# A change to a kernel

A Trainium2 kernel in raw Bass. Each change is traced through the code before it is run; then its result is given, and at the end why.

## The inputs

From the reference program:

~~~python
kernel_name = 'mk_audio_tower_d1_tok_audfeat512_r4_f71301'
~~~

The reference program's inputs, by name, type and shape:

~~~text
x: float32 [64, 750, 64]
L0_tok_weight: float32 [128, 192]
L0_tok_bias: float32 [1, 128]
L0_attn_f_in_proj: float32 [512, 128]
L0_attn_f_conv_w: float32 [256, 4]
L0_attn_f_conv_b: float32 [256]
L0_attn_f_x_proj: float32 [40, 256]
L0_attn_f_dt_w: float32 [256, 8]
L0_attn_f_dt_b: float32 [256]
L0_attn_f_A_log: float32 [256, 16]
L0_attn_f_Dv: float32 [256]
L0_attn_f_out_proj: float32 [128, 256]
L0_attn_b_in_proj: float32 [512, 128]
L0_attn_b_conv_w: float32 [256, 4]
L0_attn_b_conv_b: float32 [256]
L0_attn_b_x_proj: float32 [40, 256]
L0_attn_b_dt_w: float32 [256, 8]
L0_attn_b_dt_b: float32 [256]
L0_attn_b_A_log: float32 [256, 16]
L0_attn_b_Dv: float32 [256]
L0_attn_b_out_proj: float32 [128, 256]
L0_attn_ln_g: float32 [128]
L0_attn_ln_b: float32 [128]
L0_ffn_W: float32 [7, 160, 160]
L0_ffn_b: float32 [7, 160]
~~~

## The kernel

This version passes the check below.

~~~python
from contextlib import ExitStack
import concourse.bass as bass
from concourse import mybir
F32 = mybir.dt.float32
BF16 = mybir.dt.bfloat16
ALU = mybir.AluOpType
ACT = mybir.ActivationFunctionType
SEQS, T, DM = 64, 250, 128
K2 = 96
DI, NS, RANK = 256, 16, 8
TAPS = 4
SC = 2
TC = SC * T
NCH = SEQS // SC
PHASES = 2 * NCH
TP, NT = 125, 4
PAD = TAPS - 1
TW = T + 2 * PAD
PAIRS = NS // 2
UNITS = 2 * PAIRS
TOTAL = PHASES * UNITS
RING = 5
HRING = 5
CRING = 3
WRING = 3
XR = 3 * 2 * NS + RANK
DT0 = 3 * 2 * NS
BANK = 512
UC = BANK + TC
EPS = 1e-5
EXP_SET = 6
SOFTPLUS_SET = 24
DA_AHEAD = 3
LAG = 3
CONV, GATES, XPROJ, BT, SPLIT1, Y0, SPLIT2, Y1, DT, U0, U1, UT0, UT1 = 0, 4, 5, 6, 6, 6, 7, 8, 9, 11, 12, 13, 14
TURN, TAIL0, TAIL1, TOKENS = 10, 11, 14, 15
STATS_Z, POW_Z, NORM_Z = 1, 3, 8
ADD_Z, STATS_Q, POW_Q, NORM_Q = 0, 1, 3, 5
RESIDUAL, STATS_OUT, POW_OUT, NORM_OUT, STORE = 6, 8, 9, 11, 12
W_ACT = {2: [(-2, 4), (-1, 4)], 4: [(0, 2), (1, 2), (2, 2), (3, 2)], 6: [(6, 3), (7, 3), (8, 2)], 7: [(10, 2), (11, 3), (12, 3)]}
W_POOL = {}
TURNED = sorted(list(W_ACT) + list(W_POOL))
def w_ops(table, m, k):
    found = []
    for r in sorted(table):
        for phase, at in ((m, k), (m + 1, k - UNITS)):
            done = 0
            for step, count in table[r]:
                if step == at and phase < PHASES:
                    found += [(phase, r, n) for n in range(done, done + count)]
                done += count
    return found
def w_before(table):
    found = []
    for r in sorted(table):
        done = 0
        for step, count in table[r]:
            if step < 0:
                found += [(0, r, n) for n in range(done, done + count)]
            done += count
    return found
def w_index(m, r):
    return m * len(TURNED) + TURNED.index(r)
def w_count(table, m, r):
    return m * len(table) + sorted(table).index(r) + 1
def b_products(n):
    m, k = divmod(n, UNITS)
    here = [j for j in range(k + 1) if j // 2 not in TURNED]
    return m * 2 * (PAIRS - len(TURNED)) + len(here)
def front_jobs(m):
    ends = [("y", m - 2, 0), ("y", m - 2, 1), ("dt", m, 0)] if m > 1 else [("dt", m, 0)]
    return ([("conv", m, 0), ("conv", m, 1), ("gate", m, 0), ("gate", m, 1), ("xproj", m, 0), ("bt", m, 0),
             ("split", m, 1), ends[0], ("split", m, 2), *ends[1:], ("dt", m, 1)],
            [("ut", m, 0), ("ut", m, 1)])
def all_jobs():
    early, ends = front_jobs(0)
    jobs = [("tokens", 0, 0), ("turn", 0, 0)] + early + ends + [("tokens", 1, 0)]
    for m in range(PHASES):
        i, d = divmod(m, 2)
        early, ends = front_jobs(m + 1) if m + 1 < PHASES else ([("y", m - 1, 0), ("y", m - 1, 1)], [])
        jobs += early
        jobs += [("turn", i + 1, 0)] if d == 0 and i + 1 < NCH else []
        jobs += [("tail", i - 1, 0)] if d == 0 and i > 0 else []
        jobs += ends
        jobs += [("tail", i - 1, 1)] if d == 0 and i > 0 else []
        jobs += [("tokens", i + 2, 0)] if d == 1 and i + 2 < NCH else []
    return jobs + [("y", PHASES - 1, 0), ("y", PHASES - 1, 1), ("tail", NCH - 1, 0), ("tail", NCH - 1, 1)]
JOB = {j: n for n, j in enumerate(all_jobs())}
def bank_of(*j):
    return JOB[j] % 2
def filled_at(*j):
    return JOB[j] + 1
def drained_at(*j):
    return JOB[j] // 2 + 1
def audio_tower_kernel(nc, x_t, tok_w, tok_b, dirs, ln_g, ln_b, eye, eye3, minus_eye, out):
    with ExitStack() as ctx:
        def sb(name, shape, dt=F32):
            return ctx.enter_context(nc.sbuf_tensor(name, shape, dt))
        def sem(name):
            return ctx.enter_context(nc.semaphore(name))
        tokw = sb("tokw", [K2 + 1, 2, DM])
        lng = sb("lng", [TP, DM])
        lnb = sb("lnb", [TP, DM])
        ident = sb("ident", [128, 128])
        eyes = sb("eyes", [K2, 32])
        minus32 = sb("minus32", [K2, 2, K2])
        pick = sb("pick", [K2, NS, 128], BF16)
        minus = sb("minus", [K2, 2, K2], BF16)
        inw = [sb(f"inw{d}", [128, DI]) for d in range(2)]
        convw = [sb(f"convw{d}", [128, TAPS, DI]) for d in range(2)]
        convb = sb("convb", [128, 2, 2])
        xpw = sb("xpw", [128, 2, 2, XR])
        dtw = sb("dtw", [XR, 2, DI])
        dtb = sb("dtb", [128, 2, 2])
        a_neg = sb("a_neg", [128, 2, 2, NS])
        dskip = sb("dskip", [128, 2, 2])
        skipw = sb("skipw", [128, 2, 2, 128])
        outw = sb("outw", [128, 2, 2, DM])
        half = sb("half", [TP, NT])
        xin = sb("xin", [K2 + 1, 2, TC])
        h0 = [sb(f"h0{j}", [TP, NT, DM]) for j in range(3)]
        z = [sb(f"z{j}", [TP, NT, DM]) for j in range(3)]
        zt = sb("zt", [128, SC, TW])
        stats = sb("stats", [TP, 3, NT, 6])
        meanvar = sb("meanvar", [TP, 3, NT, 2])
        minus_mean = sb("minus_mean", [TP, 3, NT])
        vareps = sb("vareps", [TP, 3, NT])
        rstd = sb("rstd", [TP, 3, NT])
        shift = sb("shift", [TP, 3, NT])
        gain = sb("gain", [TP, NT])
        xc = [sb(f"xc{j}", [128, 2, TC]) for j in range(3)]
        gate = [sb(f"gate{j}", [128, 2, TC]) for j in range(3)]
        delta = [sb(f"delta{j}", [128, 2, TC]) for j in range(2)]
        u = [sb(f"u{j}", [128, 2, TC]) for j in range(2)]
        ut = [sb(f"ut{j}", [TP, NT, DI]) for j in range(2)]
        bt = [sb(f"bt{j}", [TP, NT, NS]) for j in range(2)]
        w = [sb(f"w{j}", [TP, 2, NT, DI]) for j in range(WRING)]
        parts = [sb(f"parts{j}", [K2, TC], BF16) for j in range(2)]
        c_all = sb("c_all", [128, CRING, 2, TC])
        cwb = c_all[:].rearrange("p j n t -> p (j n t)")[:, 0:2 * TAPS * DI].rearrange("p (d k e) -> p d k e", d=2, k=TAPS)
        yts = [sb(f"yts{db}", [TP, NT * 128]) for db in range(2)]
        yg = [sb(f"yg{d}", [128, 2, TC]) for d in range(2)]
        dbl = sb("dbl", [XR, TC])
        da = [sb(f"da{j}", [128, UC]) for j in range(RING)]
        h = [sb(f"hc{j}", [128, 2 * BANK]) for j in range(HRING)]
        s = sb("s", [TP, NT, DM])
        out_sb = sb("out_sb", [TP, NT, DM])
        c_rows = [nc.dram_tensor(f"c_rows{j}", (NS, TC), F32, kind="Internal").ap() for j in range(2)]
        g_ps = [ctx.enter_context(nc.psum_tensor(f"g_ps{j}", [128, 2 * BANK], F32)) for j in range(2)]
        y_ps = [ctx.enter_context(nc.psum_tensor(f"y_ps{j}", [128, BANK], F32)) for j in range(2)]
        m_ps = [ctx.enter_context(nc.psum_tensor(f"m_ps{j}", [128, BANK], F32)) for j in range(2)]
        loaded = sem("loaded")
        setup_dve = sem("setup_dve")
        setup_act = sem("setup_act")
        setup_pool = sem("setup_pool")
        x_loaded = sem("x_loaded")
        c_written = sem("c_written")
        c_ready = [sem(f"c_ready{j}") for j in range(CRING)]
        job_filled = sem("job_filled")
        drained = [sem(f"drained{j}") for j in range(2)]
        ln_step = [sem(f"ln_step{n}") for n in range(3)]
        ln_pow = [sem(f"ln_pow{n}") for n in range(3)]
        ln_ready = [sem(f"ln_ready{n}") for n in range(3)]
        z_ready = sem("z_ready")
        u_ready = sem("u_ready")
        w_act = sem("w_act")
        w_pool = sem("w_pool")
        b_filled = sem("b_filled")
        dbx_ready = sem("dbx_ready")
        da_ready = sem("da_ready")
        scanned = sem("scanned")
        hc_ready = sem("hc_ready")
        summed = sem("summed")
        yt_ready = sem("yt_ready")
        s_ready = sem("s_ready")
        q_ready = sem("q_ready")
        h1_step = sem("h1_step")
        h1_ready = sem("h1_ready")
        out_ready = sem("out_ready")
        out_stored = sem("out_stored")
        block = ctx.enter_context(nc.Block())
        out_v = out.rearrange("(c j p) n -> c p j n", j=NT, p=TP)
        x_v = x_t.rearrange("h p (c t) -> c p h t", t=TC)
        xiw = [h[d][:, 0:DI] for d in range(2)]
        loads = [(tokw[0:K2], tok_w.rearrange("h p n -> p h n")), (tokw[K2:K2 + 1, 1, :], tok_b),
                 (lng[:], ln_g.partition_broadcast(TP)), (lnb[:], ln_b.partition_broadcast(TP)),
                 (ident[:], eye), (eyes[:], eye3), (minus32[:], minus_eye)]
        for d, (in_w, conv_w, conv_b, xproj_w, dt_w, dt_b, a_log, d_skip, out_w) in enumerate(dirs):
            loads += [(xiw[d], in_w[:, 0:DI]), (inw[d][:], in_w[:, DI:2 * DI]), (cwb[:, d], conv_w.partition_broadcast(128)), (convb[:, d], conv_b),
                      (xpw[:, d], xproj_w), (dtw[DT0:XR, d], dt_w), (dtb[:, d], dt_b), (a_neg[:, d], a_log),
                      (dskip[:, d], d_skip), (outw[:, d], out_w)]
        LOADED = 16 * len(loads)
        SETUP_DVE = 1 + RING + 2 + 1 + 2 + 2 * TAPS + 1 + 4
        def states(tile):
            return tile[:, 0:TC], tile[:, BANK:UC]
        def paired(tile):
            return tile[:, 0:2 * BANK].rearrange("p (n t) -> p n t", n=2)[:, :, 0:TC]
        def wait_drained(eng, *j):
            eng.wait_ge(drained[bank_of(*j)], drained_at(*j))
        @block.sync
        def _(sp):
            sp.dma_start(xin[0:K2], x_v[0]).then_inc(x_loaded, 16)
            for dst, src in loads:
                sp.dma_start(dst, src).then_inc(loaded, 16)
            def fetch(c):
                sp.wait_ge(job_filled, filled_at("tokens", c - 1, 0))
                sp.dma_start(xin[0:K2], x_v[c]).then_inc(x_loaded, 16)
            def store(c):
                sp.wait_ge(out_ready, c + 1)
                sp.dma_start(out_v[c], out_sb[:]).then_inc(out_stored, 16)
            def write_c(m):
                wait_drained(sp, "xproj", m, 0)
                if m > 1:
                    sp.wait_ge(hc_ready, UNITS * (m - 1))
                sp.dma_start(c_rows[m % 2], dbl[NS:2 * NS, :]).then_inc(c_written, 16)
            def spread_c(pair):
                m, r = divmod(pair, PAIRS)
                if r == 0:
                    sp.wait_ge(c_written, 16 * (m + 1))
                if pair >= CRING:
                    sp.wait_ge(hc_ready, 2 * (pair - CRING) + 2)
                rows = c_rows[m % 2][2 * r:2 * r + 2, :]
                sp.dma_start(c_all[:, pair % CRING], rows.partition_broadcast(128)).then_inc(c_ready[pair % CRING], 16)
            fetch(1)
            write_c(0)
            fetch(2)
            sp.wait_ge(setup_dve, SETUP_DVE)
            for pair in range(CRING):
                spread_c(pair)
            for m in range(PHASES):
                i, d = divmod(m, 2)
                for k in range(UNITS):
                    if k == STORE and d == 1 and i > 0:
                        store(i - 1)
                    if k == XPROJ + 1 and m + 1 < PHASES:
                        write_c(m + 1)
                    pair = (UNITS * m + k - 3) // 2 + CRING
                    if k % 2 == 1 and CRING <= pair < PHASES * PAIRS:
                        spread_c(pair)
                    if k == UNITS - 1 and d == 1 and i + 3 < NCH:
                        fetch(i + 3)
            store(NCH - 1)
            sp.wait_ge(out_stored, 16 * NCH)
        @block.tensor
        def _(pe):
            pe.wait_ge(loaded, LOADED)
            def bank(*j):
                if JOB[j] >= 2:
                    pe.wait_ge(drained[bank_of(*j)], drained_at(*j) - 1)
                return m_ps[bank_of(*j)]
            def turned(dst, src, rows, first=True, last=True):
                return pe.matmul(dst, src, ident[0:rows, 0:rows], start=first, stop=last, is_transpose=True,
                                 skip_group_check=True)
            def tokens(c):
                pe.wait_ge(x_loaded, 16 * (c + 1))
                m = bank("tokens", c, 0)
                for j in range(NT):
                    for half_k in range(2):
                        rows = K2 + half_k
                        mm = pe.matmul(m[0:TP, j * DM:(j + 1) * DM], xin[0:rows, half_k, j * TP:(j + 1) * TP],
                                       tokw[0:rows, half_k, :], start=half_k == 0, stop=half_k == 1)
                mm.then_inc(job_filled, 1)
            def turn(c):
                pe.wait_ge(z_ready, c + 1)
                m = bank("turn", c, 0)
                for j in range(NT):
                    mm = pe.transpose(m[:, j * TP:(j + 1) * TP], z[c % 3][:, j, :], ident[0:TP, 0:TP])
                mm.then_inc(job_filled, 1)
            def columns(m):
                return m[:, 0:TC].rearrange("p (s t) -> p s t", s=SC)
            def conv(p, db, part):
                d = p % 2
                if part == 0:
                    wait_drained(pe, "turn", p // 2, 0)
                m = bank("conv", p, db)
                for k in range(2 * part, 2 * part + 2):
                    moving = zt[:, :, k:k + T] if d == 0 else zt[:, :, TW - 1 - k:TW - 1 - k - T:-1]
                    mm = pe.matmul(columns(m), convw[d][:, k, db * 128:(db + 1) * 128], moving,
                                   start=k == 0, stop=k == TAPS - 1)
                if part == 1:
                    mm.then_inc(job_filled, 1)
            def gates(p, db):
                d = p % 2
                m = bank("gate", p, db)
                moving = zt[:, :, PAD:PAD + T] if d == 0 else zt[:, :, PAD + T - 1:PAD - 1:-1]
                pe.matmul(columns(m), inw[d][:, db * 128:(db + 1) * 128], moving,
                          start=True, stop=True).then_inc(job_filled, 1)
            def xproj(p):
                m = bank("xproj", p, 0)
                for db in range(2):
                    wait_drained(pe, "conv", p, db)
                    mm = pe.matmul(m[0:XR, 0:TC], xpw[:, p % 2, db, :], xc[p % 3][:, db, :],
                                   start=db == 0, stop=db == 1)
                mm.then_inc(job_filled, 1)
            def split(p, n):
                m = bank("split", p, n)
                pe.matmul(m[0:K2, 0:TC], minus[:, n - 1, :], parts[p % 2][:], start=False, stop=True,
                          skip_group_check=True).then_inc(job_filled, 1)
            def dt_proj(p, db):
                wait_drained(pe, "xproj", p, 0)
                m = bank("dt", p, db)
                pe.matmul(m[:, 0:TC], dtw[DT0:XR, p % 2, db * 128:(db + 1) * 128], dbl[DT0:XR, :],
                          start=True, stop=True).then_inc(job_filled, 1)
            def turn_b(p):
                wait_drained(pe, "xproj", p, 0)
                m = bank("bt", p, 0)
                for j in range(NT):
                    mm = turned(m[0:TP, j * NS:(j + 1) * NS], dbl[0:NS, j * TP:(j + 1) * TP], NS)
                mm.then_inc(job_filled, 1)
            def turn_u(p, db):
                pe.wait_ge(u_ready, 2 * p + db + 1)
                m = bank("ut", p, db)
                for j in range(NT):
                    mm = turned(m[0:TP, j * 128:(j + 1) * 128], u[p % 2][:, db, j * TP:(j + 1) * TP], 128)
                mm.then_inc(job_filled, 1)
            def y_back(p, db):
                m = bank("y", p, db)
                pe.matmul(m[:, 0:TC], skipw[:, p % 2, db, :], xc[p % 3][:, db, :], start=True, stop=False,
                          skip_group_check=True)
                pe.wait_ge(yt_ready, 2 * p + db + 1)
                for j in range(NT):
                    mm = turned(m[:, j * TP:(j + 1) * TP], yts[db][:, j * 128:(j + 1) * 128], TP, first=False,
                                last=j == NT - 1)
                mm.then_inc(job_filled, 1)
            def out_proj(c, part):
                for n in range(4):
                    wait_drained(pe, "y", 2 * c + n // 2, n % 2)
                m = bank("tail", c, part)
                for j in range(2):
                    at = (2 * part + j) * TP
                    for n in range(4):
                        mm = pe.matmul(m[0:TP, j * DM:(j + 1) * DM], yg[n // 2][:, n % 2, at:at + TP],
                                       outw[:, n // 2, n % 2, :], start=n == 0, stop=n == 3)
                mm.then_inc(job_filled, 1)
            def fill_g(n):
                p, k = divmod(n, UNITS)
                r, db = divmod(k, 2)
                if n >= 2:
                    pe.wait_ge(scanned, n - 1)
                g = g_ps[n % 2]
                if r in TURNED:
                    if r in W_ACT:
                        pe.wait_ge(w_act, w_count(W_ACT, p, r))
                    else:
                        pe.wait_ge(w_pool, w_count(W_POOL, p, r))
                    src = w[w_index(p, r) % WRING]
                    for e in range(2):
                        for j in range(NT):
                            at = e * BANK + j * TP
                            mm = turned(g[:, at:at + TP], src[:, e, j, db * 128:(db + 1) * 128], TP)
                    mm.then_inc(b_filled, 1)
                else:
                    if k <= 1:
                        wait_drained(pe, "split", p, 2)
                    pe.matmul(g[:, 0:TC], pick[:, 2 * r, :], parts[p % 2][:], start=True, stop=True)
                    pe.matmul(g[:, BANK:UC], pick[:, 2 * r + 1, :], parts[p % 2][:],
                              start=True, stop=True).then_inc(b_filled, 1)
            def add_up(n):
                p, k = divmod(n, UNITS)
                r, db = divmod(k, 2)
                if r == 0 and p > 0:
                    pe.wait_ge(yt_ready, 2 * (p - 1) + db + 1)
                pe.wait_ge(hc_ready, n + 1)
                for e in range(2):
                    for j in range(NT):
                        mm = turned(y_ps[db][0:TP, j * 128:(j + 1) * 128], states(h[n % HRING])[e][:, j * TP:(j + 1) * TP], 128,
                                    first=r == 0 and e == 0 and j == 0, last=r == PAIRS - 1 and e == 1)
                mm.then_inc(summed, 1)
            pe.wait_ge(setup_dve, SETUP_DVE)
            tokens(0)
            turn(0)
            for db in range(2):
                conv(0, db, 0)
                conv(0, db, 1)
            gates(0, 0)
            gates(0, 1)
            xproj(0)
            turn_b(0)
            split(0, 1)
            dt_proj(0, 0)
            split(0, 2)
            dt_proj(0, 1)
            turn_u(0, 0)
            turn_u(0, 1)
            tokens(1)
            fill_g(0)
            for m in range(PHASES):
                i, d = divmod(m, 2)
                front, more = m + 1 < PHASES, d == 0 and i + 1 < NCH
                for k in range(UNITS):
                    n = UNITS * m + k
                    if n + 1 < TOTAL:
                        fill_g(n + 1)
                    if front:
                        if CONV <= k < CONV + 4:
                            conv(m + 1, (k - CONV) // 2, (k - CONV) % 2)
                        if k == GATES:
                            gates(m + 1, 0)
                            gates(m + 1, 1)
                        if k == XPROJ:
                            xproj(m + 1)
                        if k == BT:
                            turn_b(m + 1)
                        if k == SPLIT1:
                            split(m + 1, 1)
                    if m > 0 and k == Y0:
                        y_back(m - 1, 0)
                    if m == 0 and k == Y0:
                        dt_proj(1, 0)
                    if front and k == SPLIT2:
                        split(m + 1, 2)
                    if m > 0 and k == Y1:
                        y_back(m - 1, 1)
                    if front and k == DT:
                        if m > 0:
                            dt_proj(m + 1, 0)
                        dt_proj(m + 1, 1)
                    if more and k == TURN:
                        turn(i + 1)
                    if d == 0 and i > 0 and k == TAIL0:
                        out_proj(i - 1, 0)
                    if front:
                        if k == UT0:
                            turn_u(m + 1, 0)
                        if k == UT1:
                            turn_u(m + 1, 1)
                    if d == 0 and i > 0 and k == TAIL1:
                        out_proj(i - 1, 1)
                    if d == 1 and i + 2 < NCH and k == TOKENS:
                        tokens(i + 2)
                    if n >= LAG:
                        add_up(n - LAG)
            for n in range(TOTAL - LAG, TOTAL):
                add_up(n)
            y_back(PHASES - 1, 0)
            y_back(PHASES - 1, 1)
            out_proj(NCH - 1, 0)
            out_proj(NCH - 1, 1)
        @block.scalar
        def _(act):
            act.wait_ge(loaded, LOADED)
            act.activation(a_neg[:], a_neg[:], ACT.Exp).then_inc(setup_act, 1)
            def bank(*j):
                act.wait_ge(job_filled, filled_at(*j))
                return m_ps[bank_of(*j)]
            def tokens(c):
                if c >= 3:
                    act.wait_ge(h1_ready, c - 2)
                m = bank("tokens", c, 0)
                act.activation(h0[c % 3][:].rearrange("p j n -> p (j n)"), m[0:TP, :],
                               ACT.Copy).then_inc(drained[bank_of("tokens", c, 0)], 1)
            def norm_z(c):
                act.wait_ge(ln_ready[0], c + 1)
                if c >= 3:
                    act.wait_ge(s_ready, c - 2)
                for j in range(NT):
                    op = act.activation(z[c % 3][:, j, :], h0[c % 3][:, j, :], ACT.Identity,
                                        bias=shift[:, 0, j:j + 1],
                                        scale=rstd[:, 0, j:j + 1])
                op.then_inc(z_ready, 1)
            def zt_copy(c):
                m = bank("turn", c, 0)
                act.activation(zt[:, :, PAD:PAD + T], m[:, 0:TC].rearrange("p (s t) -> p s t", s=SC),
                               ACT.Copy).then_inc(drained[bank_of("turn", c, 0)], 1)
            def silus(p):
                d = p % 2
                if p >= 3:
                    act.wait_ge(job_filled, filled_at("y", p - 3, 1))
                    act.wait_ge(u_ready, 2 * (p - 3) + 2)
                for db in range(2):
                    m = bank("conv", p, db)
                    act.activation(xc[p % 3][:, db, :], m[:, 0:TC], ACT.Silu,
                                   bias=convb[:, d, db:db + 1]).then_inc(drained[bank_of("conv", p, db)], 1)
            def gates(p, db):
                if p >= 3:
                    wait_drained(act, "y", p - 3, db)
                m = bank("gate", p, db)
                act.activation(gate[p % 3][:, db, :], m[:, 0:TC],
                               ACT.Silu).then_inc(drained[bank_of("gate", p, db)], 1)
            def xproj(p):
                if p > 0:
                    act.wait_ge(job_filled, filled_at("bt", p - 1, 0))
                    act.wait_ge(c_written, 16 * p)
                if p > 1:
                    act.wait_ge(b_filled, UNITS * (p - 1))
                m = bank("xproj", p, 0)
                act.activation(dbl[:], m[0:XR, 0:TC], ACT.Copy)
                act.activation(parts[p % 2][:], m[0:K2, 0:TC],
                               ACT.Copy).then_inc(drained[bank_of("xproj", p, 0)], 1)
            def split(p, n):
                m = bank("split", p, n)
                act.activation(parts[p % 2][:], m[0:K2, 0:TC], ACT.Copy).then_inc(drained[bank_of("split", p, n)], 1)
            def softplus(p, db):
                if p > 1:
                    act.wait_ge(u_ready, 2 * (p - 2) + db + 1)
                m = bank("dt", p, db)
                act.activation(delta[p % 2][:, db, :], m[:, 0:TC], ACT.Softplus,
                               bias=dtb[:, p % 2, db:db + 1]).then_inc(drained[bank_of("dt", p, db)], 1)
            def bt_copy(p):
                if p > 1 and W_POOL:
                    act.wait_ge(w_pool, len(W_POOL) * (p - 1))
                m = bank("bt", p, 0)
                act.activation(bt[p % 2][:].rearrange("p j n -> p (j n)"), m[0:TP, 0:NT * NS],
                               ACT.Copy).then_inc(drained[bank_of("bt", p, 0)], 1)
            def ut_copy(p, db):
                m = bank("ut", p, db)
                act.activation(ut[p % 2][:, :, db * 128:(db + 1) * 128],
                               m[0:TP, :].rearrange("p (j e) -> p j e", j=NT),
                               ACT.Copy).then_inc(drained[bank_of("ut", p, db)], 1)
            def make_w(p, r, n):
                e, j = divmod(n, NT)
                if n == 0:
                    wait_drained(act, "bt", p, 0)
                    wait_drained(act, "ut", p, 1)
                    if w_index(p, r) >= WRING:
                        q, v = divmod(w_index(p, r) - WRING, len(TURNED))
                        act.wait_ge(b_filled, UNITS * q + 2 * TURNED[v] + 2)
                op = act.activation(w[w_index(p, r) % WRING][:, e, j, :], ut[p % 2][:, j, :], ACT.Copy,
                                    scale=bt[p % 2][:, j, 2 * r + e:2 * r + e + 1])
                if n == 2 * NT - 1:
                    op.then_inc(w_act, 1)
            def yt_copy(p, db):
                act.wait_ge(summed, UNITS * p + UNITS - 1 + db)
                if p > 0:
                    act.wait_ge(job_filled, filled_at("y", p - 1, db))
                act.activation(yts[db][:], y_ps[db][0:TP, :], ACT.Copy).then_inc(yt_ready, 1)
            def out_half(c, part):
                if c > 0:
                    act.wait_ge(out_ready, c)
                m = bank("tail", c, part)
                act.activation(s[:, 2 * part:2 * part + 2, :].rearrange("p j n -> p (j n)"), m[0:TP, 0:2 * DM],
                               ACT.Copy, scale=0.5).then_inc(drained[bank_of("tail", c, part)], 1)
            def norm_q(c):
                act.wait_ge(ln_ready[1], c + 1)
                for j in range(NT):
                    op = act.activation(s[:, j, :], s[:, j, :], ACT.Identity, bias=shift[:, 1, j:j + 1],
                                        scale=rstd[:, 1, j:j + 1])
                op.then_inc(q_ready, 1)
            def norm_out(c):
                if c > 0:
                    act.wait_ge(out_stored, 16 * c)
                act.wait_ge(ln_ready[2], c + 1)
                for j in range(NT):
                    op = act.activation(out_sb[:, j, :], s[:, j, :], ACT.Identity, bias=shift[:, 2, j:j + 1],
                                        scale=gain[:, j:j + 1])
                op.then_inc(out_ready, 1)
            def load_set(which):
                act.add_instruction(mybir.InstLoadActFuncSet(name=nc.get_next_instruction_name(),
                                                             act_func_set_id=which, ins=[], outs=[]))
            def decay(n):
                p, k = divmod(n, UNITS)
                r, db = divmod(k, 2)
                if r == 0:
                    wait_drained(act, "dt", p, db)
                if n >= RING:
                    act.wait_ge(scanned, n - (RING - 1))
                steps = delta[p % 2][:, db, :].rearrange("p (s t) -> p s t", s=SC)[:, :, 1:T]
                for j in range(2):
                    op = act.activation(states(da[n % RING])[j].rearrange("p (s t) -> p s t", s=SC)[:, :, 1:T], steps, ACT.Exp,
                                        scale=a_neg[:, p % 2, db, 2 * r + j:2 * r + j + 1])
                op.then_inc(da_ready, 1)
            act.wait_ge(setup_dve, SETUP_DVE)
            tokens(0)
            norm_z(0)
            zt_copy(0)
            silus(0)
            gates(0, 0)
            gates(0, 1)
            xproj(0)
            bt_copy(0)
            split(0, 1)
            load_set(SOFTPLUS_SET)
            softplus(0, 0)
            split(0, 2)
            softplus(0, 1)
            load_set(EXP_SET)
            for n in range(DA_AHEAD):
                decay(n)
            ut_copy(0, 0)
            ut_copy(0, 1)
            tokens(1)
            for op in w_before(W_ACT):
                make_w(*op)
            for m in range(PHASES):
                i, d = divmod(m, 2)
                front, more = m + 1 < PHASES, d == 0 and i + 1 < NCH
                for k in range(UNITS):
                    n = UNITS * m + k
                    if n + DA_AHEAD < TOTAL:
                        decay(n + DA_AHEAD)
                    if m > 0 and k in (LAG - 1, LAG):
                        yt_copy(m - 1, k - LAG + 1)
                    if front:
                        if k == GATES:
                            silus(m + 1)
                            gates(m + 1, 0)
                            gates(m + 1, 1)
                            load_set(EXP_SET)
                        if k == XPROJ:
                            xproj(m + 1)
                        if k == BT:
                            bt_copy(m + 1)
                        if k == SPLIT1:
                            split(m + 1, 1)
                        if k == SPLIT2:
                            split(m + 1, 2)
                        if k == DT:
                            load_set(SOFTPLUS_SET)
                            softplus(m + 1, 0)
                            softplus(m + 1, 1)
                            load_set(EXP_SET)
                    if more and k == NORM_Z:
                        norm_z(i + 1)
                    if more and k == TURN:
                        zt_copy(i + 1)
                    if d == 0 and i > 0 and k == TAIL0:
                        out_half(i - 1, 0)
                    if front:
                        if k == UT0:
                            ut_copy(m + 1, 0)
                        if k == UT1:
                            ut_copy(m + 1, 1)
                    if d == 0 and i > 0 and k == TAIL1:
                        out_half(i - 1, 1)
                    for op in w_ops(W_ACT, m, k):
                        make_w(*op)
                    if d == 1 and i + 2 < NCH and k == TOKENS:
                        tokens(i + 2)
                    if d == 1 and i > 0:
                        if k == NORM_Q:
                            norm_q(i - 1)
                        if k == NORM_OUT:
                            norm_out(i - 1)
            yt_copy(PHASES - 1, 0)
            yt_copy(PHASES - 1, 1)
            out_half(NCH - 1, 0)
            out_half(NCH - 1, 1)
            norm_q(NCH - 1)
            norm_out(NCH - 1)
        @block.gpsimd
        def _(pool):
            pool.memset(half[:], -0.5).then_inc(setup_pool, 1)
            pool.wait_ge(loaded, LOADED)
            def spread(row):
                return row[:].unsqueeze(1).broadcast_to([TP, NT, DM])
            def power(n, c):
                pool.wait_ge(ln_step[n], 2 * c + 2)
                pool.tensor_scalar(minus_mean[:, n, :], meanvar[:, n, :, 0], -1.0, None, ALU.mult)
                pool.tensor_scalar(vareps[:, n, :], meanvar[:, n, :, 1], EPS, None, ALU.add).then_inc(ln_pow[n], 1)
                pool.wait_ge(ln_pow[n], 2 * c + 1)
                pool.tensor_tensor(rstd[:, n, :], vareps[:, n, :], half[:], ALU.pow).then_inc(ln_pow[n], 1)
                pool.wait_ge(ln_pow[n], 2 * c + 2)
                if n == 2:
                    pool.tensor_scalar(gain[:], rstd[:, n, :], 1.0, None, ALU.add)
                pool.tensor_tensor(shift[:, n, :], minus_mean[:, n, :], rstd[:, n, :],
                                   ALU.mult).then_inc(ln_ready[n], 1)
            def make_u(p, db):
                wait_drained(pool, "dt", p, db)
                if p > 1:
                    pool.wait_ge(dbx_ready, b_products(UNITS * (p - 1) - 1))
                    pool.wait_ge(job_filled, filled_at("ut", p - 2, db))
                pool.tensor_tensor(u[p % 2][:, db, :], delta[p % 2][:, db, :], xc[p % 3][:, db, :],
                                   ALU.mult).then_inc(u_ready, 1)
            def make_w(p, r, n):
                e, j = divmod(n, NT)
                if n == 0:
                    wait_drained(pool, "bt", p, 0)
                    wait_drained(pool, "ut", p, 0)
                    wait_drained(pool, "ut", p, 1)
                    if w_index(p, r) >= WRING:
                        q, v = divmod(w_index(p, r) - WRING, len(TURNED))
                        pool.wait_ge(b_filled, UNITS * q + 2 * TURNED[v] + 2)
                op = pool.tensor_scalar(w[w_index(p, r) % WRING][:, e, j, :], ut[p % 2][:, j, :],
                                        bt[p % 2][:, j, 2 * r + e:2 * r + e + 1], None, ALU.mult)
                if n == 2 * NT - 1:
                    op.then_inc(w_pool, 1)
            def times_c(n):
                pair = n // 2
                pool.wait_ge(c_ready[pair % CRING], 16 * (pair // CRING + 1))
                pool.wait_ge(scanned, n + 1)
                hc = paired(h[n % HRING])
                pool.tensor_tensor(hc, hc, c_all[:, pair % CRING], ALU.mult).then_inc(hc_ready, 1)
            def add_z(c):
                wait_drained(pool, "tail", c, 0)
                wait_drained(pool, "tail", c, 1)
                pool.tensor_tensor(s[:], s[:], z[c % 3][:], ALU.add).then_inc(s_ready, 1)
            def residual(c):
                pool.wait_ge(q_ready, c + 1)
                pool.tensor_tensor(s[:], s[:], spread(lng), ALU.mult).then_inc(h1_step, 1)
                pool.wait_ge(h1_step, 2 * c + 1)
                pool.tensor_tensor(s[:], s[:], spread(lnb), ALU.add).then_inc(h1_step, 1)
                pool.wait_ge(h1_step, 2 * c + 2)
                pool.tensor_tensor(s[:], s[:], h0[c % 3][:], ALU.add).then_inc(h1_ready, 1)
            pool.wait_ge(setup_pool, 1)
            power(0, 0)
            make_u(0, 0)
            make_u(0, 1)
            for op in w_before(W_POOL):
                make_w(*op)
            for m in range(PHASES):
                i, d = divmod(m, 2)
                front, more = m + 1 < PHASES, d == 0 and i + 1 < NCH
                for k in range(UNITS):
                    n = UNITS * m + k
                    if n > 0:
                        times_c(n - 1)
                    for op in w_ops(W_POOL, m, k):
                        make_w(*op)
                    if front and k == U0:
                        make_u(m + 1, 0)
                    if front and k == U1:
                        make_u(m + 1, 1)
                    if more and k == POW_Z:
                        power(0, i + 1)
                    if i > 0:
                        if d == 1 and k == ADD_Z:
                            add_z(i - 1)
                        if d == 1 and k == POW_Q:
                            power(1, i - 1)
                        if d == 1 and k == RESIDUAL:
                            residual(i - 1)
                        if d == 1 and k == POW_OUT:
                            power(2, i - 1)
            times_c(TOTAL - 1)
            add_z(NCH - 1)
            power(1, NCH - 1)
            residual(NCH - 1)
            power(2, NCH - 1)
        @block.vector
        def _(dve):
            dve.memset(zt[:], 0.0).then_inc(setup_dve, 1)
            for j in range(RING):
                dve.memset(da[j][:], 0.0).then_inc(setup_dve, 1)
            for j in range(2):
                dve.memset(g_ps[j][:, TC:BANK], 0.0).then_inc(setup_dve, 1)
            dve.memset(xin[K2:K2 + 1, :, :], 1.0).then_inc(setup_dve, 1)
            dve.wait_ge(loaded, LOADED)
            dve.tensor_copy(pick[:], eyes[:, 0:NS].unsqueeze(2).broadcast_to([K2, NS, 128])).then_inc(setup_dve, 1)
            dve.tensor_copy(minus[:], minus32[:]).then_inc(setup_dve, 1)
            for d in range(2):
                for k in range(TAPS):
                    dve.tensor_tensor(convw[d][:, k, :], xiw[d], cwb[:, d, k, :],
                                      ALU.mult).then_inc(setup_dve, 1)
                for db in range(2):
                    dve.tensor_scalar(skipw[:, d, db, :], ident[:], dskip[:, d, db:db + 1], None,
                                      ALU.mult).then_inc(setup_dve, 1)
            dve.wait_ge(setup_act, 1)
            dve.tensor_scalar(a_neg[:], a_neg[:], -1.0, None, ALU.mult).then_inc(setup_dve, 1)
            def statistics(n, src, c):
                for j in range(NT):
                    op = dve.bn_stats(stats[:, n, j, :], src[:, j, :])
                op.then_inc(ln_step[n], 1)
                dve.wait_ge(ln_step[n], 2 * c + 1)
                for j in range(NT):
                    op = dve.bn_aggr(meanvar[:, n, j, :], stats[:, n, j, :])
                op.then_inc(ln_step[n], 1)
            def times_b(n):
                p, k = divmod(n, UNITS)
                r, db = divmod(k, 2)
                dve.wait_ge(u_ready, 2 * p + db + 1)
                dve.wait_ge(b_filled, n + 1)
                g = paired(g_ps[n % 2])
                dve.tensor_tensor(g, u[p % 2][:, db, :].unsqueeze(1).broadcast_to([128, 2, TC]), g,
                                  ALU.mult).then_inc(dbx_ready, 1)
            def scan(n):
                p, k = divmod(n, UNITS)
                dve.wait_ge(da_ready, n + 1)
                if n >= HRING:
                    dve.wait_ge(summed, n - (HRING - 1))
                if k // 2 in TURNED:
                    dve.wait_ge(b_filled, n + 1)
                else:
                    dve.wait_ge(dbx_ready, b_products(n))
                dve.tensor_tensor_scan(h[n % HRING][:, 0:UC], da[n % RING][:], g_ps[n % 2][:, 0:UC], 0.0,
                                       ALU.mult, ALU.add).then_inc(scanned, 1)
            def gated(p, db):
                d = p % 2
                wait_drained(dve, "gate", p, db)
                dve.wait_ge(job_filled, filled_at("y", p, db))
                if p > 1:
                    dve.wait_ge(job_filled, filled_at("tail", p // 2 - 1, 1))
                dst = yg[d][:, db, :].rearrange("p (s t) -> p s t", s=SC)
                dst = dst if d == 0 else dst[:, :, ::-1]
                y = m_ps[bank_of("y", p, db)][:, 0:TC]
                dve.tensor_tensor(dst, gate[p % 3][:, db, :].rearrange("p (s t) -> p s t", s=SC),
                                  y.rearrange("p (s t) -> p s t", s=SC),
                                  ALU.mult).then_inc(drained[bank_of("y", p, db)], 1)
            wait_drained(dve, "tokens", 0, 0)
            statistics(0, h0[0], 0)
            for m in range(PHASES):
                i, d = divmod(m, 2)
                more = d == 0 and i + 1 < NCH
                for k in range(UNITS):
                    n = UNITS * m + k
                    if m > 0 and k in (Y0 + 1, Y1 + 1):
                        gated(m - 1, 0 if k == Y0 + 1 else 1)
                    if (k // 2) not in TURNED:
                        times_b(n)
                    scan(n)
                    if more and k == STATS_Z:
                        wait_drained(dve, "tokens", i + 1, 0)
                        dve.wait_ge(z_ready, i + 1)
                        statistics(0, h0[(i + 1) % 3], i + 1)
                    if i > 0 and d == 1 and k == STATS_Q:
                        dve.wait_ge(s_ready, i)
                        if i > 1:
                            dve.wait_ge(q_ready, i - 1)
                        statistics(1, s, i - 1)
                    if i > 0 and d == 1 and k == STATS_OUT:
                        dve.wait_ge(h1_ready, i)
                        if i > 1:
                            dve.wait_ge(out_ready, i - 1)
                        statistics(2, s, i - 1)
            gated(PHASES - 1, 0)
            gated(PHASES - 1, 1)
            for n, ready in ((1, s_ready), (2, h1_ready)):
                dve.wait_ge(ready, NCH)
                dve.wait_ge((q_ready, out_ready)[n - 1], NCH - 1)
                statistics(n, s, NCH - 1)
def kernel(x, L0_tok_weight, L0_tok_bias, L0_attn_ln_g, L0_attn_ln_b, L0_ffn_W, L0_ffn_b, **attn):
    import numpy as np
    import concourse.bacc as bacc
    from concourse.bass_utils import run_bass_kernel_spmd
    nc = bacc.Bacc("TRN2", target_bir_lowering=False, num_devices=1)
    arrays = {}
    def given(name, a):
        arrays[name] = np.ascontiguousarray(a)
        return nc.dram_tensor(name, arrays[name].shape, mybir.dt.from_np(arrays[name].dtype), kind="ExternalInput").ap()
    def halves(a):
        return np.moveaxis(np.asarray(a).reshape(2, 128, *np.asarray(a).shape[1:]), 0, 1)
    tokens = np.asarray(x).reshape(SEQS * T, 2 * K2)
    x_t = given("x_t", tokens.T.reshape(2, K2, SEQS * T))
    tok_w = given("tok_w", np.asarray(L0_tok_weight).T.reshape(2, K2, DM))
    tok_b = given("tok_b", np.asarray(L0_tok_bias).reshape(1, DM))
    dirs = []
    for d in "fb":
        w = {k[len("L0_attn_f_"):]: np.asarray(v) for k, v in attn.items() if k.startswith(f"L0_attn_{d}_")}
        dt_rows, bc_rows = w["x_proj"][:RANK], w["x_proj"][RANK:]
        rows = np.concatenate([bc_rows, bc_rows, bc_rows, dt_rows])
        dirs.append((given(f"{d}_in_w", w["in_proj"].T), given(f"{d}_conv_w", w["conv_w"].T),
                     given(f"{d}_conv_b", halves(w["conv_b"])), given(f"{d}_xproj_w", halves(rows.T)),
                     given(f"{d}_dt_w", w["dt_w"].T), given(f"{d}_dt_b", halves(w["dt_b"])),
                     given(f"{d}_a_log", halves(w["A_log"])), given(f"{d}_d_skip", halves(w["Dv"])),
                     given(f"{d}_out_w", halves(w["out_proj"].T))))
    ln_g, ln_b = given("ln_g", L0_attn_ln_g), given("ln_b", L0_attn_ln_b)
    eye = given("eye", np.eye(128, dtype=np.float32))
    eye3 = given("eye3", np.tile(np.eye(32, dtype=np.float32), (3, 1)))
    minus = np.zeros((K2, 2, K2), np.float32)
    for n in range(2):
        for row in range(32 * (n + 1), K2):
            minus[row, n, row] = -1.0
    minus_eye = given("minus_eye", minus)
    out = nc.dram_tensor("out", (SEQS * T, DM), F32, kind="ExternalOutput").ap()
    audio_tower_kernel(nc, x_t, tok_w, tok_b, dirs, ln_g, ln_b, eye, eye3, minus_eye, out)
    r = run_bass_kernel_spmd(nc, [arrays], core_ids=[0])
    return r.results[0]["out"].reshape(SEQS, T, DM)
~~~

## The check

Each version is built for the chip and then run in the instruction-level simulator with its race detector on. The run must end, and the outputs must be finite and agree with the reference within bounds. A version can fail by a data race, a semaphore race, a deadlock, NaN or inf, wrong values, a read of memory that it has not written, or a refusal by the build. The simulator fills memory that was never written with NaN and refuses most reads of bytes that still belong to an earlier tile. The race detector takes semaphore waits and drains, with what follows from them, as order. Queue order serves between TensorE's matmuls and transposes, except in the row-tile case below; on another engine it does not order a compute instruction's write after an earlier compute instruction's read, whatever the distance. It also counts as data races, when nothing orders them, two engines on one PSUM bank and 32-partition quadrant, reads included; two matmuls from different row tiles of one tiling mode into one bank and quadrant; and two Pool instructions in which different Q7 cores both read or both write the same 16 partitions, the cores being counted from each operand's start partition. A wait on an engine's compute instruction covers its earlier compute instructions. Most reads of SBUF or PSUM bytes last written under another tensor's name are refused, padding included.

## Change 1, to the kernel above

~~~diff
--- before.py
+++ after.py
@@ -37,7 +37,7 @@
 STATS_Z, POW_Z, NORM_Z = 1, 3, 8
 ADD_Z, STATS_Q, POW_Q, NORM_Q = 0, 1, 3, 5
 RESIDUAL, STATS_OUT, POW_OUT, NORM_OUT, STORE = 6, 8, 9, 11, 12
-W_ACT = {2: [(-2, 4), (-1, 4)], 4: [(0, 2), (1, 2), (2, 2), (3, 2)], 6: [(6, 3), (7, 3), (8, 2)], 7: [(10, 2), (11, 3), (12, 3)]}
+W_ACT = {3: [(0, 2), (1, 2), (2, 2), (3, 2)], 5: [(5, 2), (6, 2), (7, 2), (8, 2)], 7: [(10, 2), (11, 2), (12, 2), (13, 2)]}
 W_POOL = {}
 TURNED = sorted(list(W_ACT) + list(W_POOL))
 def w_ops(table, m, k):
~~~

### Trace

1. The diff has one hunk, the `W_ACT` table.
   - Keys 2, 4, 6, 7 become 3, 5, 7, and the steps at -2 and -1 vanish.
   - Directly or through `TURNED` it touches `w_ops`, `w_before`, `w_index`, `w_count`, `b_products`, the `w` ring (WRING = 3), semaphores `w_act`, `b_filled` and `dbx_ready`, and the choice between the pick path and the turned path in `fill_g`, `times_b` and `scan`.

2. Counts per pair: r=3 has 2+2+2+2 = 8 at steps 0..3, r=5 has 8 at 5..8, and r=7 has 8 at 10..13. `make_w` increments at `n == 2 * NT - 1`, which is n=7, so each pair gives one increment. `w_count(W_ACT, p, r)` is 3p+1, 3p+2 and 3p+3, made in that order on ACT. `w_before` returns an empty list, and nothing else needed its entries, since unit 4 (r=2) is now a pick product.

3. `b_products`: there are 10 per phase.
   - For n=5: j=0..5, giving 6.
   - For n=8: j=0..5 and 8, giving 7.
   - For n=13: 6 plus 8, 9, 12, 13, giving 10.
   - DVE issues `times_b` for the same k, so `dbx_ready` reaches each value just before the `scan` that waits for it. In `make_u(2, db)` the wait is `b_products(15)` = 10, the last product of phase 0.

4. Ring reuse: `w_index` = 3m + v, so a slot equals v. For (1,3) the index is 3, q=0, v=0, and the wait is `b_filled` >= 2*3+2 = 8, which is units 0..7 filled. Both readers of w[0], units 6 and 7, are covered. For (1,7): index 5, q=0, v=2, and the wait is 16, covering units 14 and 15. Overwriting is guarded.

5. Are the sources ready? At m=0, k=0 ACT runs `make_w(0,3,0)`, which waits for "bt" and for "ut" db=1. Both copies were issued by ACT in the prologue, and the waits are on their completion increments. The waits on the later ut copy cover the earlier one. Pick columns 2r and 2r+1 for r=2, 4, 6 are at most 13, inside NS=16; `parts[0]` stays until `xproj(2)`, which waits for `b_filled` >= 16.

6. Does each `w` arrive before PE blocks on it? PE at iteration k issues `fill_g(n + 1)` first.
   - r=3: unit 6 is filled at PE k=5, and ACT finishes at k=3. ACT at k=3 waits for `scanned` >= 2 in `decay(6)`, and its `yt_copy` and front work do not apply there for m=0. This resolves.
   - r=5: unit 10 is filled at PE k=9, and ACT finishes at its k=8. ACT k=4..8 needs conv, gate, xproj, bt and split jobs that PE issues at k<=7. None of those lies behind `fill_g(10)`, so this also resolves.

7. r=7: unit 14 is filled at PE k=13. The line `pe.wait_ge(w_act, w_count(W_ACT, p, r))` asks for 3 at m=0. ACT has made 6 of the 8 parts by k=12, and parts 6 and 7 belong to step 13, so `w_act` is 2 when ACT enters k=13. What does ACT do before those parts?
   - First comes `decay(16)`: it needs `scanned` >= 12 and `drained` for ("dt", 1, 0). Units 0..13 can be filled and scanned, and the softplus ran at k=9, so it passes.
   - Next, `if k == UT0: ut_copy(m + 1, 0)` with UT0 = 13 and front true. Its `bank` waits for `job_filled` >= `filled_at("ut", 1, 0)`.
   - Only afterwards comes `for op in w_ops(W_ACT, m, k): make_w(*op)`.

8. Who increments `job_filled` to that value? `turn_u(1, 0)` on PE at k=13, under `if k == UT0`. The same PE iteration begins with `fill_g(14)`, whose wait for `w_act` >= 3 stands ahead of it in the PE stream. PE therefore waits for ACT's last part of r=7, while ACT waits for PE's turn job. `filled_at` is the exact job number plus 1, and no other job has been numbered past it, so the threshold cannot be met by another increment. In the old table r=7 ended at step 12, before `ut_copy` at 13; the new step (13, 2) crosses that line.

9. Could an earlier fault be met in units 0..13? The g banks are guarded by `scanned` >= n-1 before each fill, `times_b` waits for `b_filled`, and turned scans wait for `b_filled` n+1. `h` slots wait for `summed`, C slots for `hc_ready`. The newly picked and newly turned pairs use the same guards, and no unordered access is found.

10. Weighing: the cycle at m=0, k=13 is independent of timing, because both waits sit in fixed instruction streams. It blocks DVE at `scan(14)`, Pool after it, and the output stores. No earlier race or wrong value was found, so the forecast is a deadlock between PE at `fill_g(14)` and ACT at `ut_copy(1, 0)`.

Verdict before the run: it deadlocks (chance of passing: 2 in 100).

### Result

The version deadlocked.

~~~text
DeadlockException: Deadlock detected!
simulate(): machine quiescent with 26 timeline(s) still parked — deadlock:
  core 0 I-109: parked on SemWait { wait: SyncWait { sync_type: semaphore, id: 129, ant_name: Some("hc_ready"), wait_mode: sem_ge_imm, wait_value: Some(16), wait_reg: None }, receive_overhead_ns: 0 }
  core 0 I-1769: parked on SemWait { wait: SyncWait { sync_type: semaphore, id: 123, ant_name: Some("w_act"), wait_mode: sem_ge_imm, wait_value: Some(3), wait_reg: None }, receive_overhead_ns: 29 }
  core 0 I-22371: parked on SemWait { wait: SyncWait { sync_type: semaphore, id: 109, ant_name: Some("job_filled"), wait_mode: sem_ge_imm, wait_value: Some(27), wait_reg: None }, receive_overhead_ns: 8 }
[cut]
~~~

## Trying a fix

Steps 7 and 8 found it. The message's `w_act` 3 is PE at `fill_g(14)`; `job_filled` 27 is ACT at `ut_copy(1, 0)`, job 26. SP's `hc_ready` 16, in `spread_c(10)`, only follows. The r=7 parts must end by step 12.

~~~diff
--- before.py
+++ after.py
@@ -38,5 +38,5 @@
 ADD_Z, STATS_Q, POW_Q, NORM_Q = 0, 1, 3, 5
 RESIDUAL, STATS_OUT, POW_OUT, NORM_OUT, STORE = 6, 8, 9, 11, 12
-W_ACT = {3: [(0, 2), (1, 2), (2, 2), (3, 2)], 5: [(5, 2), (6, 2), (7, 2), (8, 2)], 7: [(10, 2), (11, 2), (12, 2), (13, 2)]}
+W_ACT = {3: [(0, 2), (1, 2), (2, 2), (3, 2)], 5: [(5, 2), (6, 2), (7, 2), (8, 2)], 7: [(9, 2), (10, 2), (11, 2), (12, 2)]}
 W_POOL = {}
 TURNED = sorted(list(W_ACT) + list(W_POOL))
~~~

ACT now issues the eighth part of r=7 at step 12, before `ut_copy` at 13, so `fill_g(14)` passes and PE reaches `turn_u`. The three turned pairs and two parts per step stay. Starting at step 9 adds only a wait on the previous phase's unit 15 and follows r=5, so the order of `w_act` holds. Later phases were recounted for r=3 and r=5 without finding another cycle; a race hidden behind the early stop remains the small risk. Chance of passing: 93 in 100.

The patched version passed the check.

The run confirms that with r = 7 on steps 9 to 12 the program ends and the check passes; the patched version was not run on a chip. The patch cures the cycle and gives up only the use of step 13, where the change had put two parts. "must end by step 12" is too strong: the code also allows the `w_ops` loop to stand ahead of `if k == UT0`, untested. "adds only a wait" is wrong as well: `make_w` already had that `b_filled` wait, and the patch moves it one step earlier.

## Why change 1 failed

The rule comes from the code: a wait is met only if its increment does not stand behind a wait that depends on it. Before the change, r = 7 ended at `(12, 3)`, one step ahead of `UT0`. A chip would hang too (not run): both waits sit in fixed instruction streams, and the Trainium skill's page on debugging hangs lists unsatisfiable semaphore waits as a cause.

The trace in hindsight. Steps 7 and 8 decided it, with the part counts right.

Step 8 has a false clause: "no other job has been numbered past it". `("ut", 1, 1)` is job 27, one past `("ut", 1, 0)` at 26. The threshold stays unmet because PE fills jobs in order and only jobs 0..25 are filled when it parks at `fill_g(14)`.

The deadlock left part of step 9's finding of no unordered access in units 0..13 unsettled: `add_up(10)` to `add_up(13)` stand behind `fill_g(14)` on PE and had not run. The pass of the patched version supports it: the pairs r = 3 and r = 5 and the turned set are the same there, and only the steps of r = 7 differ.

To carry over. When parts of a split job are moved to later steps of an in-order engine, find the step at which the increment is made and every wait that now stands before it, in that step or in an earlier one. Then check that none of those waits needs, directly or through another engine, work which the consumer issues only after its own wait for that increment.
